# A change to a kernel

A Trainium2 kernel in raw Bass. Each change is traced through the code before it is run; then its result is given, and at the end why.

## The inputs

From the reference program:

~~~python
kernel_name = 'mk_conv_attn_hybrid_d4_conv_nhwc384_r4_16881e'
~~~

The reference program's inputs, by name, type and shape:

~~~text
x: float32 [16, 16, 16, 96]
L0_conv_ln1_w: float32 [96]
L0_conv_ln1_b: float32 [96]
L0_conv_qkv_w: float32 [96, 288]
L0_conv_qkv_b: float32 [288]
L0_conv_proj_w: float32 [96, 96]
L0_conv_proj_b: float32 [96]
L0_conv_rpb_table: float32 [225, 12]
L0_conv_ln2_w: float32 [96]
L0_conv_ln2_b: float32 [96]
L0_conv_mlp_w1: float32 [96, 384]
L0_conv_mlp_b1: float32 [384]
L0_conv_mlp_w2: float32 [384, 96]
L0_conv_mlp_b2: float32 [96]
L1_conv_n1_g: float32 [96]
L1_conv_n1_b: float32 [96]
L1_conv_w_in: float32 [96, 192]
L1_conv_b_in: float32 [192]
L1_conv_k_conv: float32 [3, 3, 1, 192]
L1_conv_on_g: float32 [192]
L1_conv_on_b: float32 [192]
L1_conv_w_out: float32 [192, 96]
L1_conv_b_out: float32 [96]
L1_conv_n2_g: float32 [96]
L1_conv_n2_b: float32 [96]
L1_conv_w1: float32 [96, 384]
L1_conv_b1: float32 [384]
L1_conv_w2: float32 [384, 96]
L1_conv_b2: float32 [96]
L2_attn_Wqkv: float32 [96, 1152]
L2_attn_Wproj: float32 [384, 96]
L2_attn_bproj: float32 [96]
L2_ffn_W1: float32 [384, 96]
L2_ffn_b1: float32 [384]
L2_ffn_W2: float32 [96, 384]
L2_ffn_b2: float32 [96]
L3_attn_Wk: float32 [96, 96]
L3_attn_Wq: float32 [96, 96]
L3_attn_Wv: float32 [96, 96]
L3_attn_Wp: float32 [96, 96]
L3_attn_bp: float32 [96]
L3_ffn_gate_w: float32 [96, 4]
L3_ffn_gate_b: float32 [4]
L3_ffn_w1: float32 [4, 96, 384]
L3_ffn_b1: float32 [4, 384]
L3_ffn_w2: float32 [4, 384, 96]
L3_ffn_b2: float32 [4, 96]
~~~

## The kernel

This version passes the check below. Parts that the changes do not touch are left out, as marked.

~~~python
from contextlib import ExitStack
import numpy as np
import concourse.bass as bass
from concourse import mybir
F32 = mybir.dt.float32
BF16 = mybir.dt.bfloat16
ALU = mybir.AluOpType
ACT = mybir.ActivationFunctionType
AX = mybir.AxisListType
P = 128
IMAGES = 16
SIDE = 16
TOK = SIDE * SIDE
C = 96
TILES = IMAGES * TOK // P
HID = 4 * C
KH = HID // P
LN_EPS = 1e-5
WS = 8
WTOK = WS * WS
H0 = 12
D0 = C // H0
CI = 2 * C
# ... lines 24 to 27 left out
GRID = SIDE + 2
GROUPS = 5
GIMG = IMAGES // GROUPS
GT = 2 * GIMG
# ... lines 32 to 34 left out
def after(eng, sem, count):
    if not isinstance(count, int) or count > 0:
        eng.wait_ge(sem, count)
def alone(eng, k):
    eng.wait_ge(k.started, 1)
def pairs(eng, steps, body):
    for s in range(2):
        body(s, s, s == 0)
    with eng.Fori(1, steps // 2) as g:
        for s in range(2):
            body(g * 2 + s, s, False)
class Core:
# ... lines 47 to 50 left out
    def sb(self, name, shape, dt=F32, ctx=None):
        return (ctx or self.ctx).enter_context(self.nc.sbuf_tensor(name, shape, dt))
    def sems(self, prefix, names):
        self.sem[prefix] = {n: self.nc.alloc_semaphore(name=f"{prefix}_{n}") for n in names.split()}
        self.live += self.sem[prefix].values()
        return self.sem[prefix]
# ... lines 57 to 71 left out
def in_turn(steps, body):
    for n in range(steps):
        body(n, n % 2, n == 0, n == steps - 1)
# ... lines 75 to 79 left out
def halves(pe, out, weights, moving, **flags):
    for i in range(2):
        columns = slice(64 * i, 64 * i + 64)
        last = pe.matmul(out[columns], weights[:, columns], moving, **flags)
    return last
# ... lines 85 to 88 left out
def normalise(pool, k, s, n, count, y, bias, free, tiles=None):
# ... lines 90 to 95 left out
    mean = tiles_of(k.MV, tiles, count)[:, :, 0:1]
# ... lines 97 to 110 left out
def next_first_step(pool, k, s, steps):
    count, bias = k.next_norm
    pool.wait_ge(s["mv"], 4)
    normalise(pool, k, s, steps, count, k.Y[0][:, 0:count, :], bias, steps, 0)
def add_new(dve, k, s, n, count, new):
    x = tiles_of(k.X, n * count, count)
    dve.tensor_tensor(x, x, new, ALU.add).then_inc(s["x"], 1)
def statistics(dve, k, s, n, count, unrolled=True):
    alone(dve, k)
    dve.wait_ge(s["x"], n + 1)
    after(dve, s["mv"], n)
    for t in range(count):
        last = dve.bn_stats(k.stats[:, t, :], k.X[:, bass.ds(n * count + t, 1), :])
    last.then_inc(s["bn"], 1)
    alone(dve, k)
    dve.wait_ge(s["bn"], n + 1)
    if unrolled:
        for t in range(count):
            last = dve.bn_aggr(k.MV[:, n * count + t, :], k.stats[:, t, :])
        last.then_inc(s["mv"], 1)
        return
    for t in range(count):
        last = dve.bn_aggr(k.aggr[:, t, :], k.stats[:, t, :])
    last.then_inc(s["ag"], 1)
    dve.wait_ge(s["ag"], n + 1)
    dve.tensor_copy(tiles_of(k.MV, n * count, count), k.aggr[:, 0:count, :]).then_inc(s["mv"], 1)
def add_and_stats(dve, k, s, n, count, new):
    add_new(dve, k, s, n, count, new)
    statistics(dve, k, s, n, count)
LN_SEMS = "var centred rstd y xb x bn ag mv "
# ... lines 141 to 143 left out
def setup(k, bank, a):
    nc = k.nc
    s = k.sems("set", "x0 x1 x2 x3 w wr pad ones bv bvwp bp cst bias bn ag mv")
    sb = k.sb
    k.X = sb("X", [P, TILES, C])
    k.MV = sb("MV", [P, TILES, 2])
    k.ident = sb("ident", [P, P])
# ... lines 151 to 154 left out
    k.ones = sb("ones", [P, P])
# ... lines 156 to 160 left out
    k.hT = [sb(f"hT{i}", [C, 512]) for i in range(2)]
    loads, table_loads = [], []
    def weight(name, shape, src, dst=None):
# ... lines 164 to 184 left out
    for wx in range(2):
        for qy in range(WS):
            src = bass.AP(tensor=table.tensor, offset=qy * span * H0, ap=[[H0, WS], [span * H0, WS], [1, WS * H0]])
            p0 = wx * WTOK + qy * WS
            table_loads.append((bias0r[p0:p0 + WS].rearrange("q (y x) h -> q y (x h)", y=WS), src))
    def mlp(p, g, b, w1, b1, w2, b2):
        return dict(g=column(p + "g", g), b=column(p + "b", b), w1=weight(p + "w1", [C, HID], w1),
                    b1=weight(p + "b1", [P, KH], b1.rearrange("(k p) -> p k", p=P)),
                    w2=weight(p + "w2", [P, KH, C], w2.rearrange("(k p) c -> p k c", p=P)), b2=row(p + "b2", b2))
# ... lines 194 to 196 left out
    first, loads = loads, k.late
# ... lines 198 to 200 left out
    k.win = sb("w_in", [C, 2 * P])
# ... lines 202 to 204 left out
    k.kconv, k.wout = sb("k_conv", [P, 2, 9]), sb("w_out", [P, 2, C])
    k.stack2 = weight("stack2", [P, CI - P], a["stack2"])
    for j, p0, channels in ((0, 0, slice(0, P)), (1, 0, slice(P, CI)), (1, CI - P, slice(P, CI))):
        rows = slice(p0, p0 + channels.stop - channels.start)
# ... lines 209 to 213 left out
    k.mixer = weight("mixer", [P, 2, TOK], a["mixer"].rearrange("(j p) t -> p j t", p=P))
    k.mlp1 = mlp("m1", a["L1_conv_n2_g"], a["L1_conv_n2_b"], a["L1_conv_w1"], a["L1_conv_b1"],
                 a["L1_conv_w2"], a["L1_conv_b2"])
    wide = [C, PAIRS2, 2, 64]
    k.wq2, k.wk2 = sb("w_q2", wide), sb("w_k2", wide)
    for part, t in enumerate((k.wq2, k.wk2)):
# ... lines 220 to 226 left out
    k.bp2 = row("w_bp2", a["L2_attn_bproj"])
# ... lines 228 to 246 left out
    k.g76, k.g19 = HID // GROUPS, C // GROUPS
    k.less1, k.less2 = sb("f_less1", [k.g76, GROUPS, C]), sb("f_less2", [k.g19, GROUPS, HID])
    k.part = sb("f_part", [P, 2, GROUPS])
    k.mean = sb("f_mean", [P, 2, GROUPS])
    k.f1 = weight("f_w1", [k.g76, GROUPS, C], a["L2_ffn_W1"][0:GROUPS * k.g76, :].rearrange("(g o) c -> o g c", g=GROUPS))
    k.f2 = weight("f_w2", [k.g19, GROUPS, HID], a["L2_ffn_W2"][0:GROUPS * k.g19, :].rearrange("(g o) c -> o g c", g=GROUPS))
    def x_load(eng, image):
        src = a["x"].rearrange("b (y i) w d -> (i w) (b y) d", i=WS)
# ... lines 255 to 272 left out
        pool.tensor_copy(k.bias0[:].rearrange("p h k -> p k h"), bias0r[:, ::-1, :]).then_inc(s["bias"], 1)
# ... lines 274 to 282 left out
        for dst, src in first:
            act.dma_start(dst, src, allow_slow_non_contiguous=True).then_inc(s["w"], 16)
        for dst, src in table_loads:
# ... lines 286 to 301 left out
        last = dve.bn_stats(k.stats[:, 6 + t, :], k.X[:, 2 * i + t, None, :])
# ... lines 303 to 305 left out
        last = dve.bn_aggr(k.MV[:, 2 * i + t, :], k.stats[:, 6 + t, :])
    last.then_inc(s["mv"], 1)
def window_attention(k, bank, begin):
    nc = k.nc
    s = k.sems("wa", LN_SEMS + "late init pad bq T hT qk q kx vp v sc add mx sub exp pt pte av rec a oT oTe pj")
    with ExitStack() as ctx:
        def sb(name, shape, dt=F32):
            return k.sb("wa_" + name, shape, dt, ctx)
# ... lines 314 to 324 left out
        rec = sb("rec", [P, H0 // 2, 2, 1])
        A = [sb(f"a{i}", [P, 2, C]) for i in range(2)]
        AT = sb("at", [C, TOK])
        scale = float(D0) ** -0.5
        with nc.Block() as block:
# ... lines 330 to 358 left out
            def _(pe):
# ... lines 360 to 378 left out
                def scores(u):
# ... lines 380 to 385 left out
                    for w in range(2):
                        o = (2 * t + w) * WTOK
                        for g in range(3):
                            rows = slice(32 * g, 32 * g + 32)
# ... lines 390 to 413 left out
                def outputs_t(n):
                    pe.wait_ge(s["a"], 2 * n + 2)
                    pe.wait_ge(s["hT"], min(n + 5, IMAGES))
                    for t in range(2):
                        rows = bank[0][0:C, t * P:(t + 1) * P].rearrange("p (i v c) -> p v i c", i=WS, v=2)
# ... lines 419 to 455 left out
            def _(act):
# ... lines 457 to 477 left out
                def values(n):
                    act.wait_ge(s["vp"], n + 1)
                    after(act, s["av"], 2 * n - 6)
                    for half in range(2):
                        rows = slice(half * WTOK, (half + 1) * WTOK)
                        src = bank[1][rows, 0:4 * C].rearrange("p (v j i d) -> p v j i d", v=4, i=2, d=D0)
# ... lines 484 to 505 left out
            def _(dve):
                def heads_out(u):
                    n, t = u // 2, u % 2
                    dve.wait_ge(s["av"], u + 1)
# ... lines 510 to 512 left out
                    dve.reciprocal(rec[:], o[:, :, 16:18, None]).then_inc(s["rec"], 1)
                    dve.wait_ge(s["rec"], u + 1)
                    dve.tensor_tensor(A[n % 2][:, t, :].rearrange("p (j i d) -> p j i d", j=H0 // 2, i=2),
                                      o[:, :, 0:16].rearrange("p j (i d) -> p j i d", i=2),
                                      rec[:].broadcast_to([P, H0 // 2, 2, D0]), ALU.mult).then_inc(s["a"], 1)
                def residual(n):
                    dve.wait_ge(s["pj"], n + 1)
                    dve.wait_ge(s["xb"], n + 1)
                    add_new(dve, k, s, n, 2, bank[0][:, 0:2 * C].rearrange("p (t c) -> p t c", t=2))
                def keys_by_head(n):
                    dve.wait_ge(s["qk"], n + 1)
                    after(dve, s["sc"], 2 * n - 2)
                    dve.scalar_tensor_tensor(out=kx[n % 2][:], in0=bank[1][0:C, None, TOK:2 * TOK].broadcast_to([C, G4, TOK]),
                                             scalar=k.bk0[:], in1=k.headmask[:, :, None].broadcast_to([C, G4, TOK]),
                                             op0=ALU.add, op1=ALU.mult).then_inc(s["kx"], 1)
                def maxima(u):
                    dve.wait_ge(s["add"], u + 1)
                    dve.tensor_reduce(mx[u % 4][:, :, 0], S[u % 4][:], AX.X, ALU.max).then_inc(s["mx"], 1)
                def biased_scores(u):
                    x = S[u % 4]
                    dve.wait_ge(s["sc"], u + 1)
                    if u == 0:
                        dve.wait_ge(k.sem["set"]["bias"], 1)
                    after(dve, s["pt"], 2 * u - 6)
                    dve.tensor_tensor(x[:].rearrange("p (g j) k -> p g (j k)", g=3), k.banks[:, 3:6, 0:G4 * WTOK],
                                      k.bias0[:].rearrange("p (g j) k -> p g (j k)", g=3), ALU.add).then_inc(s["add"], 1)
# ... lines 539 to 542 left out
                last.then_inc(s["init"], 1)
                dve.wait_ge(s["init"], 1)
# ... lines 545 to 551 left out
                for u in range(FIRST, LAST + 1):
                    n, odd = u // 2, u % 2 == 1
                    if not odd and 0 <= n - 3 < IMAGES:
                        residual(n - 3)
# ... lines 556 to 558 left out
                        keys_by_head(n + 1)
                    if 0 <= u < HALVES:
                        biased_scores(u)
                        maxima(u)
                    if odd and 0 <= n - 3 < IMAGES:
# ... lines 564 to 572 stand in the diff
        with nc.Block() as block:
            @block.gpsimd
            def _(pool):
                k.clear_retired()
                def body(n, slot, first):
                    normalise(pool, k, s, n, 4, k.Y[slot][:, 0:4, :], w["b2"], n - 1)
                pairs(pool, steps, body)
# ... lines 580 to 588 stand in the diff
                                          start=(j == 0), stop=(j == KH - 1))
                    last.then_inc(s["down"], 1)
                def body(n, slot, first):
                    pe.wait_ge(s["y"], n + 1)
                    after(pe, s["hT"], n)
                    for t in range(4):
                        last = pe.transpose(bank[6][0:C, t * P:(t + 1) * P], k.Y[slot][:, t, :], k.ident[:])
                    last.then_inc(s["T"], 1)
                    if not first:
                        down(n - 1, 1 - slot)
                    pe.wait_ge(s["hT"], n + 1)
# ... lines 600 to 606 stand in the diff
                def body(n, slot, first):
                    after(act, s["down"], n - 1)
                    for j in range(KH):
                        act.wait_ge(s["up"], KH * n + j + 1)
                        act.activation(G[slot][:, j, :], bank[3 * slot + j][:], ACT.Gelu, bias=w["b1"][:, j:j + 1]).then_inc(s["gelu"], 1)
                pairs(act, steps, body)
            @block.vector
            def _(dve):
                def residual(n):
                    dve.wait_ge(s["down"], n + 1)
# ... lines 617 to 629 stand in the diff
    s = k.sems("cm", LN_SEMS + "z T hT in p taps acc1 conv ct loc mix bn2 ag2 va2 rs2 of2 z2 zT zTe out diag init")
    with ExitStack() as ctx:
        def sb(name, shape, dt=F32):
            return k.sb("cm_" + name, shape, dt, ctx)
        NARROW = CI - P
        part = (P, NARROW)
        grid = [sb(f"g{i}", [P, 2, GRID, GRID]) for i in range(2)]
        acc = [sb(f"acc{i}", [P, TOK]) for i in range(2)]
        acc1 = sb("accb", [P, TOK])
        diag = sb("diag", [P, 6, NARROW])
# ... lines 640 to 647 stand in the diff
            def _(pool):
                k.clear_retired()
# ... lines 650 to 655 stand in the diff
                pool.wait_ge(s["init"], 1)
                low, high = slice(0, NARROW), slice(NARROW, P)
                column = k.kconv[:, 1, :].rearrange("p (y x) -> p x y", x=3)
                for i in range(2):
                    pool.tensor_tensor(diag[low, 3 * i:3 * i + 3, :], k.stack2[low, None, :].broadcast_to([NARROW, 3, NARROW]),
                                       column[low, 2 * i, :, None].broadcast_to([NARROW, 3, NARROW]), ALU.mult).then_inc(s["diag"], 1)
                pool.tensor_tensor(diag[high, 0:3, :], k.stack2[high, None, :].broadcast_to([NARROW, 3, NARROW]),
                                   column[high, 1, :, None].broadcast_to([NARROW, 3, NARROW]), ALU.mult).then_inc(s["diag"], 1)
                pool.memset(diag[high, 3:6, :], 0.0).then_inc(s["diag"], 1)
                pool.wait_ge(s["diag"], 4)
                def rstd2(n):
                    pool.wait_ge(s["ag2"], n + 1)
                    after(pool, s["z2"], n)
                    pool.tensor_tensor(v2[:], ag2[:, :, 1:2], k.eps[:, 0:2, :], ALU.add).then_inc(s["va2"], 1)
                    pool.tensor_scalar(m2[:, :, 0], ag2[:, :, 0], -1.0, 0.0, ALU.mult, ALU.add).then_inc(s["va2"], 1)
                    pool.wait_ge(s["va2"], 2 * n + 2)
                    pool.tensor_tensor(r2[:], v2[:], k.minus_half[:, 0:2, :], ALU.pow).then_inc(s["rs2"], 1)
                    pool.wait_ge(s["rs2"], n + 1)
                    pool.tensor_tensor(o2[:], m2[:], r2[:], ALU.mult).then_inc(s["of2"], 1)
# ... lines 675 to 681 left out
            @block.tensor
            def _(pe):
                def mix(n):
                    pe.wait_ge(s["loc"], n + 1)
# ... lines 686 to 708 stand in the diff
                    after(pe, s["hT"], n)
                    for t in range(2):
                        last = pe.transpose(bank[0][0:C, t * P:(t + 1) * P], k.Y[slot][:, t, :], k.ident[:])
                    last.then_inc(s["T"], 1)
                def widen(n, slot):
# ... lines 714 to 720 stand in the diff
                    after(pe, s["acc1"], n)
                    for i in range(6):
                        y, single = i % 3, i // 3
                        last = pe.matmul(bank[3][64 * (i % 2):64 * (i % 2) + 64, 0:TOK], diag[:, i, :],
                                         grid[slot][:, 1, y:y + SIDE, 2 * single:2 * single + SIDE],
# ... lines 726 to 732 stand in the diff
                        tok = slice(t * P, (t + 1) * P)
                        pe.transpose(bank[2][:, t * CI:t * CI + P], acc[slot][:, tok], k.ident[:])
                        last = pe.matmul(bank[2][:, t * CI + P:(t + 1) * CI], acc1[:, tok], k.stack2[:], start=True, stop=True)
                    last.then_inc(s["ct"], 1)
# ... lines 737 to 758 stand in the diff
                def zt(n):
                    act.wait_ge(s["zT"], n + 1)
                    after(act, s["out"], n)
                    for j in range(2):
                        n_rows = part[j]
                        last = act.activation(ZT[0:n_rows, j, :, :], bank[5][0:n_rows, j * 2 * P:(j + 1) * 2 * P].rearrange("p (t q) -> p t q", t=2),
                                              ACT.Identity, bias=k.onb[0:n_rows, j:j + 1], scale=k.ong[0:n_rows, j:j + 1])
                    last.then_inc(s["zTe"], 1)
                def tokens(n, slot):
                    act.wait_ge(s["T"], n + 1)
                    after(act, s["in"], n - 1)
                    act.activation(k.hT[slot][:, 0:TOK], bank[0][0:C, 0:TOK], ACT.Identity, bias=k.b3[:], scale=k.g3[:]).then_inc(s["hT"], 1)
                def normalised(n):
# ... lines 772 to 783 stand in the diff
                                              ACT.Identity, bias=k.bin[rows, j:j + 1])
# ... lines 785 to 808 stand in the diff
                    dve.wait_ge(s["mix"], n + 1)
                    after(dve, s["va2"], 2 * n)
                    for t in range(2):
                        last = dve.bn_stats(st2[:, t, :], mixed[n % 2][:, t * CI:(t + 1) * CI])
                    last.then_inc(s["bn2"], 1)
                    alone(dve, k)
                    dve.wait_ge(s["bn2"], n + 1)
                    for t in range(2):
                        last = dve.bn_aggr(ag2[:, t, :], st2[:, t, :])
                    last.then_inc(s["ag2"], 1)
# ... lines 819 to 861 stand in the diff
        A = [sb(f"a{i}", [P, PAIRS2, TOK]) for i in range(2)]
        B = [sb(f"b{i}", [P, PAIRS2, TOK]) for i in range(2)]
        V = [sb(f"v{i}", [P, 2, H2, 64]) for i in range(2)]
        E = [sb(f"e{i}", [P, 2, 2, TOK]) for i in range(4)]
        ET = [sb(f"et{i}", [P, 2, 2, TOK]) for i in range(2)]
        NM = [sb(f"nm{i}", [P, 2, 2]) for i in range(4)]
        SU = [sb(f"su{i}", [P, 2, 2]) for i in range(4)]
        RC = [sb(f"rc{i}", [P, 2, 2, 1]) for i in range(4)]
        OT = [sb(f"ot{i}", [P, PAIRS2, TOK]) for i in range(2)]
        scale = float(D2) ** -0.5
        GROUPS2 = 2 * IMAGES
        CYCLES = GROUPS2 + 2
        FILL = (4, 5, 6, 4)
        def turned(v, i):
            return bank[FILL[2 * (v % 2) + i]].rearrange("p (c q) -> p c q", c=2)
        with nc.Block() as block:
# ... lines 878 to 886 stand in the diff
                    pool.wait_ge(s["rec"], v + 1)
                    e = E[v % 4][:].rearrange("p i c q -> p (i c) q")
# ... lines 889 to 902 stand in the diff
                def scores(v):
                    n, p, b = v // PAIRS2, v % PAIRS2, 2 * (v % 2)
                    if p == 0:
                        pe.wait_ge(s["ea"], 4 * n + 2)
                        pe.wait_ge(s["ed"], 2 * n + 2)
                    after(pe, s["exp"], v - 1)
                    for c in range(2):
                        for i in range(2):
                            rows = slice(64 * i, 64 * i + 64)
                            last = pe.matmul(bank[b + i][:, c * TOK:(c + 1) * TOK], A[n % 2][rows, p, c * P:(c + 1) * P],
                                             B[n % 2][rows, p, :], start=True, stop=True)
                    last.then_inc(s["sc"], 1)
                def tokens(m, c):
                    pe.wait_ge(s["y"], m + 1)
                    after(pe, s["ot"], c - 1)
                    for t in range(2):
                        last = pe.transpose(bank[7][0:C, t * P:(t + 1) * P], k.Y[m % 2][:, t, :], k.ident[:])
                    last.then_inc(s["T"], 1)
                def turn(v, i):
                    c, f = v // 2 + 1, 2 * (v % 2) + i
                    m = (c - 1) // 2 + 1
                    pe.wait_ge(s["nrm"], v + 1)
                    if f == 0 and c % 2 == 1:
                        pe.wait_ge(s["ea"], 4 * m + 1 if m < IMAGES else 4 * m)
                    elif f == 0:
                        after(pe, s["x"], (c - 1) // 2)
                        pe.wait_ge(s["eta"], 2 * c - 2)
                    elif f == 1 and c % 2 == 1:
                        if m < IMAGES:
                            pe.wait_ge(s["ed"], 2 * m + 1)
                        else:
                            pe.wait_ge(s["ea"], 4 * m - 1)
                    elif f == 1:
                        if m < IMAGES:
                            pe.wait_ge(s["ed"], 2 * m + 2)
                        pe.wait_ge(s["etd"], 2 * c - 3)
                    elif f == 2 and c % 2 == 1:
                        pe.wait_ge(s["ea"], 4 * m)
                    elif f == 2:
                        if m < IMAGES:
                            pe.wait_ge(s["ea"], 4 * m + 2)
                        pe.wait_ge(s["etd"], 2 * c - 2)
                    else:
                        pe.wait_ge(s["eta"], 2 * c - 1)
# ... lines 947 to 949 left out
                    last.then_inc(s["et"], 1)
                def project(m, j, b):
# ... lines 952 to 957 left out
                    last.then_inc(s["pj"], 1)
                def out(n):
                    pe.wait_ge(s["ot"], 2 * n + 2)
                    for t in range(2):
                        for p in range(PAIRS2):
                            last = halves(pe, bank[4][:, t * C:(t + 1) * C], OT[n % 2][:, p, t * P:(t + 1) * P], k.wp2[:, p, :],
                                          start=(p == 0), stop=(p == PAIRS2 - 1))
                    last.then_inc(s["out"], 1)
# ... lines 966 to 1022 left out
            def _(act):
                def exps(v):
# ... lines 1025 to 1028 left out
                    for i in range(2):
                        for c in range(2):
                            last = act.activation(E[v % 4][:, i, c, :], bank[b + i][:, c * TOK:(c + 1) * TOK], ACT.Exp,
                                                  bias=NM[v % 4][:, i, c:c + 1], accum_out=SU[v % 4][:, i, c:c + 1])
# ... lines 1033 to 1041 left out
                def project(m, j, b):
# ... lines 1043 to 1049 left out
                    else:
                        after(act, s["av"], 2 * (m - 1))
                        act.activation(V[m % 2][:, j - 4, :, 0:D2], bank[b][:, 0:H2 * D2].rearrange("p (h d) -> p h d", d=D2), ACT.Copy).then_inc(s["ea"], 1)
# ... lines 1053 to 1055 left out
                act.wait_ge(s["init"], 1)
# ... lines 1057 to 1079 left out
            def _(dve):
                def maxima(v):
                    b = 2 * (v % 2)
                    dve.wait_ge(s["sc"], v + 1)
                    after(dve, s["exp"], v - 3)
                    dve.tensor_reduce(NM[v % 4][:], k.banks[:, b:b + 2, :].rearrange("p i (c q) -> p i c q", c=2),
                                      AX.X, ALU.max, negate=True).then_inc(s["nm"], 1)
                def inverse(v):
                    dve.wait_ge(s["exp"], v + 1)
                    after(dve, s["nrm"], v - 3)
                    dve.reciprocal(RC[v % 4][:, :, :, 0], SU[v % 4][:]).then_inc(s["rec"], 1)
                def turned_out(v, i):
                    dve.wait_ge(s["et"], 2 * v + i + 1)
                    after(dve, s["av"], v // 2)
                    dve.tensor_copy(ET[v % 2][:, i, :, :], turned(v, i)).then_inc(s["etd"], 1)
                def project(m, j, b):
                    dve.wait_ge(s["pj"], 6 * m + j + 1)
                    after(dve, s["sc"], PAIRS2 * (m - 1))
                    if j == 1:
                        dve.tensor_scalar(A[m % 2][:, 2:4, :], bank[b][:].rearrange("p (a b) -> p a b", a=2), scale, None, ALU.mult).then_inc(s["ed"], 1)
                    else:
                        dve.tensor_copy(B[m % 2][:, 0:2, :], bank[b][:].rearrange("p (a b) -> p a b", a=2)).then_inc(s["ed"], 1)
                def heads_out(g):
                    n, h = g // 2, g % 2
                    dve.wait_ge(s["av"], g + 1)
                    after(dve, s["out"], n - 1)
                    dve.tensor_copy(OT[n % 2][:, 2 * h:2 * h + 2, :], bank[7].rearrange("p (u q) -> p u q", u=2)).then_inc(s["ot"], 1)
                def residual(n):
# ... lines 1108 to 1121 stand in the diff
                    n, m = c // 2, c // 2 + 1
                    even, turning = c % 2 == 0, 1 <= c <= GROUPS2
                    if 0 <= c - 2 < GROUPS2:
                        heads_out(c - 2)
                    if c < GROUPS2:
# ... lines 1127 to 1133 left out
                    if c < GROUPS2:
                        inverse(2 * c)
                    if even and m < IMAGES:
                        project(m, 1, 5)
                    if not even and n >= 1:
                        residual(n - 1)
                    if c < GROUPS2:
# ... lines 1141 to 1151 stand in the diff
        return k.sb("bf_" + name, shape, dt, ctx)
    w1T = sb("w1T", [C, HID])
    w2T = sb("w2T", [P, KH, C])
    hT = sb("hT", [C, GT * P])
    H = [sb(f"H{i}", [P, KH, GT * P]) for i in range(2)]
    Z = sb("Z", [P, GT, C])
    am, ar, cc = sb("am", [P, 2]), sb("ar", [P, 2]), sb("cc", [P, 2, 4])
    half = GT * P // 2
    def scales(dve, i, g, src, done):
        dve.wait_ge(s[src], g + 1)
        dve.tensor_scalar(cc[:, i, 3:4], ar[:, i:i + 1], EPS_Q, None, ALU.add).then_inc(s[f"top{i}"], 1)
        dve.wait_ge(s[f"top{i}"], g + 1)
        dve.reciprocal(cc[:, i, 0:1], cc[:, i, 3:4]).then_inc(s[f"inv{i}"], 1)
        dve.tensor_scalar(cc[:, i, 1:2], cc[:, i, 3:4], (QB - EPS_Q) / QB, None, ALU.mult)
        dve.tensor_scalar(cc[:, i, 2:3], cc[:, i, 3:4], -(QB - EPS_Q) / QB, None, ALU.mult)
        dve.wait_ge(s[f"inv{i}"], g + 1)
        dve.tensor_scalar(cc[:, i, 0:1], cc[:, i, 0:1], QB, None, ALU.mult).then_inc(s[done], 1)
    def gpsimd(pool):
# ... lines 1170 to 1174 left out
        for g in range(GROUPS):
# ... lines 1176 to 1178 left out
    def tensor(pe):
        def up(g):
            pe.wait_ge(s["hT"], g + 1)
            for j in range(KH):
                for i in range(2):
                    u = 2 * j + i
                    after(pe, s["h"], 6 * g + u - 3)
                    halves(pe, bank[2 + u % 4][:, 0:half], w1T[:, j * P:(j + 1) * P], hT[:, i * half:(i + 1) * half], start=True, stop=True).then_inc(s["up"], 1)
        def down(g):
            pe.wait_ge(s["gelu"], KH * (g + 1))
# ... lines 1189 to 1194 left out
            last.then_inc(s["down"], 1)
        def tokens(g):
# ... lines 1197 to 1200 left out
            last.then_inc(s["T"], 1)
# ... lines 1202 to 1311 left out
def causal_attention(k, bank, ctx, nxt):
    s = k.sem["ca"]
    prev = k.sem["bf"]
    NJ = 4
# ... lines 1316 to 1319 left out
    def sb(name, shape, dt=F32):
        return k.sb("ca_" + name, shape, dt, ctx)
    A = [sb(f"a{i}", [P, R]) for i in range(2)]
    B = [sb(f"b{i}", [P, R]) for i in range(2)]
    V = [sb(f"v{i}", [P, 2 * H3, NJ, 2 * D3]) for i in range(2)]
    Z = [sb(f"z{i}", [P, 2, P]) for i in range(2)]
# ... lines 1326 to 1331 left out
    causalT = sb("ct", [P, P], BF16)
# ... lines 1333 to 1336 left out
    def cols(h, lo, hi):
# ... lines 1338 to 1437 left out
        def out(n, i):
            if i == 0:
                if n == NG - 1:
                    pe.wait_ge(k.sem["ex"]["gate"], 1)
                pe.wait_ge(s["ote"], H3 * (n + 1))
                pe.wait_ge(s["otr"], min(H3 * (n + 1) + 1, UNITS // 2))
            for g in range(3 * i, 3 * i + 3):
                for j in range(NJ):
                    last = pe.matmul(bank[4 + j][0:C, 0:TOK], k.wp3[strip(j), g, :],
                                     OT[n % 2][strip(j)].rearrange("p (t g) -> p g t", g=H3)[:, g, :], start=(g == 0), stop=(g == H3 - 1))
            if i == 1:
                last.then_inc(s["pj"], 1)
# ... lines 1450 to 1535 left out
    def scalar(act):
# ... lines 1537 to 1545 left out
        def project(m, q, b):
# ... lines 1547 to 1551 left out
            src = bank[b][:].rearrange("p (g t) -> p g t", g=2)
# ... lines 1553 to 1562 left out
        def out(n):
            act.wait_ge(s["pj"], n + 1)
            after(act, s["bt"], 2 * n)
            for j in range(NJ):
                act.activation(OC[:, j, :], bank[4 + j][0:C, 0:TOK], ACT.Copy).then_inc(s["oc"], 1)
# ... lines 1568 to 1602 left out
    def vector(dve):
# ... lines 1604 to 1633 left out
        def residual(n, half):
            dve.wait_ge(s["bt"], 2 * n + half + 1)
            dve.wait_ge(s["xb"], n + 1)
            add_new(dve, k, s, 2 * n + half, 4, bank[6 + half][:, 0:4 * C].rearrange("p (t c) -> p t c", t=4))
# ... lines 1638 to 1667 left out
def experts(k, bank, ctx, out):
    s = k.sem["ex"]
    prev = k.sem["ca"]
    steps = TILES // 4
# ... lines 1672 to 1675 left out
    def sb(name, shape, dt=F32):
        return k.sb("ex_" + name, shape, dt, ctx)
# ... lines 1678 to 1686 left out
    def gpsimd(pool):
        def bias(n, slot):
# ... lines 1689 to 1711 left out
        for n, slot, first, last in order:
# ... lines 1713 to 1716 left out
    def tensor(pe):
# ... lines 1718 to 1731 left out
        def up(n, e, slot):
# ... lines 1733 to 1736 left out
        def down(n, e):
# ... lines 1738 to 1754 left out
        for n, slot, first, last in order:
# ... lines 1756 to 1788 left out
        for n, slot, first, last in order:
# ... lines 1790 to 1796 left out
    def vector(dve):
# ... lines 1798 to 1807 left out
        def top2(n, slot):
# ... lines 1809 to 1824 left out
            dve.tensor_reduce(rank[:], gt[:], AX.X, ALU.add).then_inc(s["gate"], 1)
            dve.wait_ge(s["gate"], GATE * n + 11)
            dve.tensor_scalar(rank[:], rank[:], 2.0, None, ALU.is_lt).then_inc(s["gate"], 1)
            dve.wait_ge(s["gate"], GATE * n + 12)
            dve.tensor_tensor(w[:], w[:], rank[:], ALU.mult).then_inc(s["gate"], 1)
            dve.wait_ge(s["gate"], GATE * n + 13)
            dve.tensor_reduce(one[:, :, 0], w[:], AX.X, ALU.add).then_inc(s["gate"], 1)
            dve.wait_ge(s["gate"], GATE * n + 14)
            dve.tensor_scalar(one[:], one[:], 1e-9, None, ALU.add).then_inc(s["gate"], 1)
# ... lines 1834 to 1836 left out
            dve.tensor_tensor(w[:], w[:], one[:].broadcast_to(full), ALU.mult).then_inc(s["gate"], 1)
        def accumulate(n, e, slot):
# ... lines 1839 to 1842 left out
            dve.wait_ge(s["down"], u + 1)
            after(dve, s["acc"], 4 * u)
            for t in range(4):
                x = k.X[:, bass.ds(n * 4 + t, 1), :]
                dve.scalar_tensor_tensor(out=x, in0=bank[4 + e % 2][:, None, t * C:(t + 1) * C], scalar=L[slot][:, t, e:e + 1],
                                         in1=x, op0=ALU.mult, op1=ALU.add).then_inc(s["acc"], 1)
# ... lines 1849 to 1852 left out
        for n, slot, first, last in order:
            if not first:
                accumulate(n - 1, EXPERTS - 1, 1 - slot)
            accumulate(n, 0, slot)
            if not last and not first:
                logits(n + 1, 1 - slot)
            accumulate(n, 1, slot)
            if not last:
                logits(1, 1) if first else top2(n + 1, 1 - slot)
            accumulate(n, 2, slot)
            if first:
                top2(1, 1)
        accumulate(steps - 1, EXPERTS - 1, 1)
    def sync(sp):
        dst = out.rearrange("b (y i) c d -> (i c) (b y) d", y=2)
        for n in range(steps):
            sp.wait_ge(s["acc"], 4 * EXPERTS * (n + 1))
            sp.dma_start(dst[:, 4 * n:4 * n + 4, :], k.X[:, 4 * n:4 * n + 4, :]).then_inc(s["st"], 16)
        sp.wait_ge(s["st"], 16 * steps)
    return Stage(gpsimd, tensor, scalar, vector, sync)
def build(nc, a, out):
    with ExitStack() as ctx:
        k = Core(nc, ctx)
        k.banks = ctx.enter_context(nc.psum_tensor("bank", [P, 8, 512], F32))
# ... lines 1877 to 1883 stand in the diff
            k.end_phase()
        with ExitStack() as own:
            for name, sems in (("bf", BF_SEMS), ("ca", CA_SEMS), ("ex", EX_SEMS)):
                k.sems(name, sems)
# ... lines 1888 to 1909 left out
def constants():
    f = np.float32
    decay, gain = 0.6, 0.4
    d = np.abs(np.arange(SIDE)[:, None] - np.arange(SIDE)[None, :])
    scan = gain * decay ** d * (1 + (d == 0))
    eye = np.eye(SIDE)
    mixer = np.eye(TOK) + 0.25 * (np.kron(eye, scan) + np.kron(scan, eye))
# ... lines 1917 to 1939 left out
~~~

## The check

Each version is built for the chip and then run in the instruction-level simulator with its race detector on. The run must end, and the outputs must be finite and agree with the reference within bounds. A version can fail by a data race, a semaphore race, a deadlock, NaN or inf, wrong values, a read of memory that it has not written, or a refusal by the build. The simulator fills memory that was never written with NaN and refuses most reads of bytes that still belong to an earlier tile. The race detector takes semaphore waits and drains, with what follows from them, as order. Queue order serves between TensorE's matmuls and transposes, except in the row-tile case below; on another engine it does not order a compute instruction's write after an earlier compute instruction's read, whatever the distance. It also counts as data races, when nothing orders them, two engines on one PSUM bank and 32-partition quadrant, reads included; two matmuls from different row tiles of one tiling mode into one bank and quadrant; and two Pool instructions in which different Q7 cores both read or both write the same 16 partitions, the cores being counted from each operand's start partition. A wait on an engine's compute instruction covers its earlier compute instructions. Most reads of SBUF or PSUM bytes last written under another tensor's name are refused, padding included.

## Change 1, to the kernel above

~~~diff
--- before.py
+++ after.py
@@ -564,9 +564,9 @@
                         statistics(dve, k, s, n - 3, 2)
                     if odd and 3 <= n + 4 < IMAGES:
                         image_stats(dve, k, k.sem["set"], n + 4)
-def mlp(k, bank, prefix, w):
+def mlp(k, bank, prefix, w, signs=False):
     nc = k.nc
-    s = k.sems(prefix, LN_SEMS + "T hT up gelu down")
+    s = k.sems(prefix, LN_SEMS + "T hT up gelu down" + (" sum total mean less sign" if signs else ""))
     steps = TILES // 4
     with ExitStack() as ctx:
         G = [k.sb(f"{prefix}_G{i}", [P, KH, 512], F32, ctx) for i in range(2)]
@@ -580,9 +580,15 @@
                 next_first_step(pool, k, s, steps)
             @block.tensor
             def _(pe):
+                def totals():
+                    pe.wait_ge(s["sum"], 2)
+                    pe.matmul(bank[7][:, 4 * C:4 * C + 2 * GROUPS], k.ones[:], k.part[:].rearrange("p i g -> p (i g)"),
+                              start=True, stop=True).then_inc(s["total"], 1)
                 def down(n, slot):
+                    after(pe, s["x"], n)
+                    if signs and n == 1:
+                        totals()
                     pe.wait_ge(s["gelu"], KH * (n + 1))
-                    after(pe, s["x"], n)
                     for t in range(4):
                         for j in range(KH):
                             last = halves(pe, bank[7][:, t * C:(t + 1) * C], G[slot][:, j, t * P:(t + 1) * P], w["w2"][:, j, :],
@@ -600,7 +606,8 @@
                     after(pe, s["gelu"], KH * (n - 1))
                     for j in range(KH):
                         halves(pe, bank[3 * slot + j], w["w1"][:, j * P:(j + 1) * P], k.hT[slot][:], start=True, stop=True).then_inc(s["up"], 1)
-                pairs(pe, steps, body)
+                for n in range(steps):
+                    body(n, n % 2, n == 0)
                 down(steps - 1, 1)
             @block.scalar
             def _(act):
@@ -617,13 +624,38 @@
                     dve.wait_ge(s["xb"], n + 1)
                     add_new(dve, k, s, n, 4, bank[7][:, 0:4 * C].rearrange("p (t c) -> p t c", t=4))
                     statistics(dve, k, s, n, 4, unrolled=False)
+                def sums():
+                    for i, (rows, t) in enumerate(((k.g76, k.f1), (k.g19, k.f2))):
+                        dve.tensor_reduce(k.part[0:rows, i, :], t[:], AX.X, ALU.add).then_inc(s["sum"], 1)
+                def means():
+                    dve.wait_ge(s["total"], 1)
+                    dve.wait_ge(s["down"], 1)
+                    for i, (rows, cols) in enumerate(((k.g76, C), (k.g19, HID))):
+                        dve.tensor_scalar(k.mean[:, i, :], bank[7][:, 4 * C + i * GROUPS:4 * C + (i + 1) * GROUPS], 1.0 / (rows * cols), None,
+                                          ALU.mult).then_inc(s["mean"], 1)
+                def signs_of(g):
+                    both = ((0, k.g76, k.f1, k.less1), (1, k.g19, k.f2, k.less2))
+                    dve.wait_ge(s["mean"], 2)
+                    for i, rows, t, less in both:
+                        dve.tensor_scalar(less[:, g, :], t[:, g, :], k.mean[0:rows, i, g:g + 1], None, ALU.is_lt).then_inc(s["less"], 1)
+                    dve.wait_ge(s["less"], 2 * g + 2)
+                    for i, rows, t, less in both:
+                        dve.scalar_tensor_tensor(out=t[:, g, :], in0=t[:, g, :], scalar=k.mean[0:rows, i, g:g + 1], in1=less[:, g, :],
+                                                 op0=ALU.is_gt, op1=ALU.subtract).then_inc(s["sign"], 1)
                 def body(n, slot, first):
                     dve.wait_ge(s["T"], n + 1)
                     after(dve, s["up"], KH * (n - 1))
                     dve.tensor_scalar(k.hT[slot][:], bank[6][0:C, :], w["g"][:], w["b"][:], ALU.mult, ALU.add).then_inc(s["hT"], 1)
+                    if signs and first:
+                        sums()
+                    if signs and n == 1:
+                        means()
                     if not first:
                         residual(n - 1)
-                pairs(dve, steps, body)
+                    if signs and 2 <= n < 2 + GROUPS:
+                        signs_of(n - 2)
+                for n in range(steps):
+                    body(n, n % 2, n == 0)
                 residual(steps - 1)
 def conv_mixer(k, bank):
     nc = k.nc
@@ -640,8 +672,9 @@
         loc = sb("loc", [P, 2, CI])
         st2, ag2 = sb("st2", [P, 2, 6]), sb("ag2", [P, 2, 2])
         v2, r2, m2, o2 = (sb(f"{name}2", [P, 2, 1]) for name in "vrmo")
-        Z = sb("z", [P, 2, CI])
+        Z = sb("z", [P, 2, 2 * P])
         ZT = sb("zT", [P, 2, 2, P])
+        TAPS = 2 * 9
         mixed = (bank[7], bank[4])
         with nc.Block() as block:
             @block.gpsimd
@@ -650,6 +683,8 @@
                 def norm(n, slot):
                     normalise(pool, k, s, n, 2, k.Y[slot][:, 0:2, :], k.bout, n - 1)
                 norm(0, 0)
+                pool.memset(Z[:, :, CI:2 * P], 0.0)
+                pool.memset(ZT[:, 1, :, :], 0.0)
                 for i in range(2):
                     last = pool.memset(grid[i][:], 0.0)
                 last.then_inc(s["init"], 1)
@@ -686,23 +721,23 @@
                     after(pe, s["z2"], n - 1)
                     for t in range(2):
                         for j in range(2):
-                            last = pe.matmul(mixed[n % 2][:, t * CI:(t + 1) * CI], k.mixer[:, j, t * P:(t + 1) * P], loc[:, j, :],
-                                             start=(j == 0), stop=(j == 1))
+                            last = halves(pe, mixed[n % 2][:, t * CI:(t + 1) * CI], k.mixer[:, j, t * P:(t + 1) * P], loc[:, j, :],
+                                          start=(j == 0), stop=(j == 1))
                     last.then_inc(s["mix"], 1)
                 def back(n):
                     pe.wait_ge(s["z2"], n + 1)
                     after(pe, s["zTe"], n)
                     for j in range(2):
                         for t in range(2):
-                            last = pe.transpose(bank[5][0:part[j], (2 * j + t) * P:(2 * j + t + 1) * P], Z[:, t, j * P:j * P + part[j]], k.ident[:])
+                            last = pe.transpose(bank[5][:, (2 * j + t) * P:(2 * j + t + 1) * P], Z[:, t, j * P:(j + 1) * P], k.ident[:])
                     last.then_inc(s["zT"], 1)
                 def out(n):
                     pe.wait_ge(s["zTe"], n + 1)
                     after(pe, s["x"], n)
                     for t in range(2):
                         for j in range(2):
-                            last = pe.matmul(bank[6][:, t * C:(t + 1) * C], ZT[0:part[j], j, t, :], k.wout[0:part[j], j, :],
-                                             start=(j == 0), stop=(j == 1))
+                            last = halves(pe, bank[6][:, t * C:(t + 1) * C], ZT[:, j, t, :], k.wout[:, j, :],
+                                          start=(j == 0), stop=(j == 1))
                     last.then_inc(s["out"], 1)
                 def tokens(n, slot):
                     pe.wait_ge(s["y"], n + 1)
@@ -714,7 +749,7 @@
                     pe.wait_ge(s["hT"], n + 1)
                     after(pe, s["p"], n)
                     for j in range(2):
-                        last = pe.matmul(bank[1][:, j * TOK:(j + 1) * TOK], k.win[:, j * P:(j + 1) * P], k.hT[slot][:, 0:TOK], start=True, stop=True)
+                        last = halves(pe, bank[1][:, j * TOK:(j + 1) * TOK], k.win[:, j * P:(j + 1) * P], k.hT[slot][:, 0:TOK], start=True, stop=True)
                     last.then_inc(s["in"], 1)
                 def taps(n, slot):
                     pe.wait_ge(s["p"], n + 1)
@@ -726,7 +761,7 @@
                                          start=(i < 2), stop=(i > 3), skip_group_check=True)
                     last.then_inc(s["taps"], 1)
                 def conv_t(n, slot):
-                    pe.wait_ge(s["conv"], 9 * (n + 1))
+                    pe.wait_ge(s["conv"], TAPS * (n + 1))
                     pe.wait_ge(s["acc1"], n + 1)
                     after(pe, s["loc"], n)
                     for t in range(2):
@@ -737,22 +772,22 @@
                 tokens(0, 0)
                 widen(0, 0)
                 pe.wait_ge(s["diag"], 4)
-                for n in range(IMAGES + 2):
+                for n in range(IMAGES + 3):
                     slot = n % 2
+                    if 1 <= n <= IMAGES:
+                        conv_t(n - 1, 1 - slot)
                     if n + 1 < IMAGES:
                         tokens(n + 1, 1 - slot)
+                    if n >= 3:
+                        back(n - 3)
                     if 1 <= n <= IMAGES:
                         mix(n - 1)
-                    if n >= 2:
-                        back(n - 2)
                     if n < IMAGES:
                         taps(n, slot)
                     if n + 1 < IMAGES:
                         widen(n + 1, 1 - slot)
-                    if n >= 2:
-                        out(n - 2)
-                    if n < IMAGES:
-                        conv_t(n, slot)
+                    if n >= 3:
+                        out(n - 3)
             @block.scalar
             def _(act):
                 act.wait_ge(s["init"], 1)
@@ -772,12 +807,12 @@
                     act.wait_ge(s["of2"], n + 1)
                     after(act, s["zT"], n)
                     for t in range(2):
-                        last = act.activation(Z[:, t, :], mixed[n % 2][:, t * CI:(t + 1) * CI], ACT.Identity, bias=o2[:, t, :], scale=r2[:, t, :])
+                        last = act.activation(Z[:, t, 0:CI], mixed[n % 2][:, t * CI:(t + 1) * CI], ACT.Identity, bias=o2[:, t, :], scale=r2[:, t, :])
                     last.then_inc(s["z2"], 1)
                 def widened(n, slot):
                     act.wait_ge(s["in"], n + 1)
                     after(act, s["taps"], n - 1)
-                    after(act, s["conv"], 9 * (n - 1))
+                    after(act, s["conv"], TAPS * (n - 1))
                     for rows, j, x in ((slice(0, P), 0, 1), (slice(0, NARROW), 1, 1), (slice(NARROW, P), 1, 0)):
                         last = act.activation(grid[slot][rows, j, 1:1 + SIDE, x:x + SIDE],
                                               bank[1][rows, j * TOK:(j + 1) * TOK].rearrange("p (i c) -> p i c", c=SIDE),
@@ -785,24 +820,24 @@
                     last.then_inc(s["p"], 1)
                 tokens(0, 0)
                 widened(0, 0)
-                for n in range(IMAGES + 2):
+                for n in range(IMAGES + 3):
                     slot = n % 2
-                    if n >= 2:
-                        normalised(n - 2)
+                    if 1 <= n <= IMAGES:
+                        act.wait_ge(s["ct"], n)
+                        after(act, s["mix"], n - 1)
+                        act.activation(loc[:], bank[2][:, 0:2 * CI].rearrange("p (t c) -> p t c", t=2), ACT.Copy).then_inc(s["loc"], 1)
                     if n + 1 < IMAGES:
                         tokens(n + 1, 1 - slot)
-                    if n >= 2:
-                        zt(n - 2)
+                    if n >= 3:
+                        zt(n - 3)
+                    if 2 <= n <= IMAGES + 1:
+                        normalised(n - 2)
                     if n < IMAGES:
                         act.wait_ge(s["taps"], n + 1)
                         after(act, s["ct"], n)
                         act.activation(acc1[:], bank[3][:, 0:TOK], ACT.Copy).then_inc(s["acc1"], 1)
                     if n + 1 < IMAGES:
                         widened(n + 1, 1 - slot)
-                    if n < IMAGES:
-                        act.wait_ge(s["ct"], n + 1)
-                        after(act, s["mix"], n)
-                        act.activation(loc[:], bank[2][:, 0:2 * CI].rearrange("p (t c) -> p t c", t=2), ACT.Copy).then_inc(s["loc"], 1)
             @block.vector
             def _(dve):
                 def norm2(n):
@@ -819,43 +854,38 @@
                 def residual(n):
                     dve.wait_ge(s["out"], n + 1)
                     dve.wait_ge(s["xb"], n + 1)
-                    add_and_stats(dve, k, s, n, 2, bank[6][:, 0:2 * C].rearrange("p (t c) -> p t c", t=2))
-                def body(n, slot, first, last):
+                    add_new(dve, k, s, n, 2, bank[6][:, 0:2 * C].rearrange("p (t c) -> p t c", t=2))
+                def body(n, slot):
                     dve.wait_ge(s["p"], n + 1)
                     after(dve, s["ct"], n - 1)
-                    o = acc[slot][:].rearrange("p (i c) -> p i c", c=SIDE)
+                    o = acc[slot][:].rearrange("p (h i c) -> p h i c", h=2, c=SIDE)
                     for tap in range(9):
-                        if tap == 1 and n >= 3:
-                            residual(n - 3)
-                        if tap == 4 and not first:
+                        if tap == 1 and n >= 4:
+                            residual(n - 4)
+                        if tap == 3 and n >= 4:
+                            statistics(dve, k, s, n - 4, 2)
+                        if tap == 6 and n >= 1:
                             norm2(n - 1)
                         y, x = divmod(tap, 3)
-                        src = grid[slot][:, 0, y:y + SIDE, x:x + SIDE]
                         kk = k.kconv[:, 0, tap:tap + 1]
-                        if tap == 0:
-                            dve.tensor_scalar(o, src, kk, None, ALU.mult).then_inc(s["conv"], 1)
-                        else:
-                            after(dve, s["conv"], 9 * n + tap)
-                            dve.scalar_tensor_tensor(out=o, in0=src, scalar=kk, in1=o, op0=ALU.mult, op1=ALU.add).then_inc(s["conv"], 1)
-                in_turn(IMAGES, body)
-                residual(IMAGES - 3)
-                norm2(IMAGES - 1)
-                residual(IMAGES - 2)
-                residual(IMAGES - 1)
-def centre_weights(pool, k, s):
-    pool.wait_ge(s["sum"], 2)
-    pool.partition_all_reduce(k.mean[:].rearrange("p i g -> p (i g)"), k.part[:].rearrange("p i g -> p (i g)"), P,
-                              bass.bass_isa.ReduceOp.add).then_inc(s["total"], 1)
-    pool.wait_ge(s["total"], 1)
-    for i, (n, w, cols) in enumerate(((k.g76, k.f1, C), (k.g19, k.f2, HID))):
-        pool.tensor_scalar(k.mean[:, i, :], k.mean[:, i, :], 1.0 / (n * cols), 0.0, ALU.mult, ALU.add).then_inc(s["mean"], 1)
-    pool.wait_ge(s["mean"], 2)
-    for i, (n, w, cols) in enumerate(((k.g76, k.f1, C), (k.g19, k.f2, HID))):
-        pool.tensor_tensor(w[:], w[:], k.mean[0:n, i, :, None].broadcast_to([n, GROUPS, cols]), ALU.subtract).then_inc(s["centre"], 1)
-        pool.wait_ge(s["centre"], i + 1)
+                        for h in range(2):
+                            top = y + h * SIDE // 2
+                            src = grid[slot][:, 0, top:top + SIDE // 2, x:x + SIDE]
+                            if tap == 0:
+                                dve.tensor_scalar(o[:, h], src, kk, None, ALU.mult).then_inc(s["conv"], 1)
+                            else:
+                                dve.wait_ge(s["conv"], TAPS * n + 2 * tap + h - 1)
+                                dve.scalar_tensor_tensor(out=o[:, h], in0=src, scalar=kk, in1=o[:, h], op0=ALU.mult, op1=ALU.add).then_inc(s["conv"], 1)
+                for n in range(IMAGES):
+                    body(n, n % 2)
+                for n in range(IMAGES - 4, IMAGES):
+                    if n == IMAGES - 3:
+                        norm2(IMAGES - 1)
+                    residual(n)
+                    statistics(dve, k, s, n, 2)
 def full_attention(k, bank):
     nc = k.nc
-    s = k.sems("fa", LN_SEMS + "sum total mean centre less sign init T hT pj ea ed sc nm exp rec nrm et eta etd av ot out")
+    s = k.sems("fa", LN_SEMS + "init T hT pj ea ed sc nm exp rec nrm et eta etd av ot out")
     with ExitStack() as ctx:
         def sb(name, shape, dt=F32):
             return k.sb("fa_" + name, shape, dt, ctx)
@@ -878,9 +908,6 @@
             @block.gpsimd
             def _(pool):
                 k.clear_retired()
-                for t in V:
-                    last = pool.memset(t[:], 0.0)
-                last.then_inc(s["init"], 1)
                 def norm(m):
                     normalise(pool, k, s, m, 2, k.Y[m % 2][:, 0:2, :], k.bp2, m - 1)
                 def probabilities(v):
@@ -889,14 +916,15 @@
                     r = RC[v % 4][:].rearrange("p i c o -> p (i c) o")
                     pool.tensor_tensor(e, e, r.broadcast_to([P, 4, TOK]), ALU.mult).then_inc(s["nrm"], 1)
                 norm(0)
+                for t in V:
+                    last = pool.memset(t[:], 0.0)
+                last.then_inc(s["init"], 1)
                 norm(1)
                 for c in range(GROUPS2):
                     if c % 2 == 0 and c // 2 + 2 < IMAGES:
                         norm(c // 2 + 2)
                     for u in range(2):
                         probabilities(2 * c + u)
-                    if c == 6:
-                        centre_weights(pool, k, s)
                 next_first_step(pool, k, s, IMAGES)
             @block.tensor
             def _(pe):
@@ -1108,14 +1136,6 @@
                     dve.wait_ge(s["out"], n + 1)
                     dve.wait_ge(s["xb"], n + 1)
                     add_new(dve, k, s, n, 2, bank[4][:, 0:2 * C].rearrange("p (t c) -> p t c", t=2))
-                def signs(g):
-                    dve.wait_ge(s["centre"], 2)
-                    for w, less in ((k.f1, k.less1), (k.f2, k.less2)):
-                        dve.tensor_scalar(less[:, g, :], w[:, g, :], 0.0, None, ALU.is_lt).then_inc(s["less"], 1)
-                    dve.wait_ge(s["less"], 2 * g + 2)
-                    for w, less in ((k.f1, k.less1), (k.f2, k.less2)):
-                        dve.scalar_tensor_tensor(out=w[:, g, :], in0=w[:, g, :], scalar=0.0, in1=less[:, g, :],
-                                                 op0=ALU.is_gt, op1=ALU.subtract).then_inc(s["sign"], 1)
                 project(0, 1, 5)
                 project(0, 2, 6)
                 for c in range(CYCLES):
@@ -1141,11 +1161,6 @@
                         inverse(2 * c + 1)
                     if not even and n >= 1:
                         statistics(dve, k, s, n - 1, 2)
-                    if c in (1, 2):
-                        rows, w = ((k.g76, k.f1), (k.g19, k.f2))[c - 1]
-                        dve.tensor_reduce(k.part[0:rows, c - 1, :], w[:], AX.X, ALU.add).then_inc(s["sum"], 1)
-                    if GROUPS2 - GROUPS <= c < GROUPS2:
-                        signs(c - GROUPS2 + GROUPS)
 def binary_ffn(k, bank, ctx, nxt):
     s = k.sem["bf"]
     def sb(name, shape, dt=F32):
@@ -1877,7 +1892,7 @@
         bank = [k.banks[:, i, :] for i in range(8)]
         begin = setup(k, bank, a)
         phases = ((window_attention, (begin,), None), (mlp, ("ml0", k.mlp0), (4, k.mlp0["b2"])), (conv_mixer, (), (2, k.bout)),
-                  (mlp, ("ml1", k.mlp1), (4, k.mlp1["b2"])), (full_attention, (), (2, k.bp2)))
+                  (mlp, ("ml1", k.mlp1, True), (4, k.mlp1["b2"])), (full_attention, (), (2, k.bp2)))
         for i, (phase, more, norm) in enumerate(phases):
             k.next_norm = phases[i + 1][2] if phase is not full_attention else (GT, None)
             phase(k, bank, *more)
~~~

### Trace

1. Hunks in order.
 - `mlp` gains `signs`, with five more semaphores.
 - `down` waits on `x` first. At n == 1 `totals` runs a matmul into bank 7 columns 384..393.
 - `pairs` becomes a Python loop for PE and DVE; Pool and ACT keep `pairs`.
 - DVE gains `sums`, `means`, `signs_of` over `k.part`, `k.mean`, `k.f1`, `k.f2`, `k.less1`, `k.less2`.
 - conv_mixer: `Z` grows to [P,2,256] with zeroed padding. `ZT[:,1]` is zeroed. `mix`, `out` and `widen` use `halves`, and `back` is full width.
 - PE and ACT loops run to IMAGES+3 with a new order.
 - Each DVE tap is split into two halves (TAPS = 18). Residual moves one image later.
 - `centre_weights` and the fa signs go away. The V memset moves after `norm(0)`.
 - `build` passes True for ml1.

2. `totals`: k.ones is [P,P], the moving operand k.part viewed as [P,10], the output [128,10] in bank 7, 384..393, inside 512. `sums` writes part rows 0..75 (g76 = 384//5 = 76) and 0..18 (g19 = 19). The other rows must be zero; `centre_weights` reduced all 128 rows too, and part is allocated in setup. Its memset is in left-out lines, but the old all-reduce read the same 128 rows under the same name, so those bytes were written and zero.

3. Is `totals` ordered in bank 7? PE at body n=2 calls down(1): `after(pe, s["x"], 1)` waits for add_new(0) to have read bank 7. Then the wait on `sum` 2, then the matmul. DVE at body n=1 runs `means()` before `residual(0)`: it waits `total` ≥ 1. But `total` comes from down(1), which waits `x` ≥ 1, and `x` 1 comes from residual(0), after `means()` on DVE. That would be a cycle if n in down and body meet that way, so the calls are counted exactly.
 - PE body(n) calls `down(n - 1, 1 - slot)`. body(1): down(0): `after(x, 0)` is no wait; `n == 1` false. body(2): down(1): waits x ≥ 1; then totals.
 - DVE body(0): sums. body(1): hT 2, then `if signs and n == 1: means()`, which waits `total` ≥ 1 and `down` ≥ 1, and only then `residual(0)`, which does add_new(0) and increments `x`.

4. Could `x` reach 1 otherwise? `x` in this prefix comes from `add_new` alone: `.then_inc(s["x"], 1)`, called only in residual(0) first. LN_SEMS names are fresh per prefix through `k.sems(prefix, ...)`. Is there a pre-increment of `x`? `after(dve, s["mv"], n)` and `dve.wait_ge(s["x"], n + 1)` in statistics(n) assume that `x` is n+1 after add_new(n), so no bias.
 `after` with count 1 is an int > 0, so it does wait. The only `total` increment in ml1 is the one in `totals`.

5. Is n in `down` the step index? `def down(n, slot)` with `pe.wait_ge(s["gelu"], KH * (n + 1))` and the final `down(steps - 1, 1)`: yes. The diff moves the wait as `after(pe, s["x"], n)` first, then `if signs and n == 1: totals()`. So the first `totals` call sits in body(2), behind x ≥ 1.ACT's `pairs` supplies gelu only, so nothing there releases either side.

6. Following that to the stop, on ml1 with steps = 32 // 4 = 8.
 - PE: body(0) does T 1 and up; body(1) does T 2, down(0) gives `down` = 1, waits hT 2, up.
 - DVE: body(1) writes hT 2, then `means()` blocks at `dve.wait_ge(s["total"], 1)`.
 - PE body(2): needs `y` 3, which Pool provides if its inputs are ready; `after(pe, s["hT"], 2)` is met. It transposes, then down(1) blocks at `x` ≥ 1.
 - `x` is 0 until residual(0), which stands behind `means()`. DVE waits for PE and PE for DVE: a cycle on every schedule. If Pool does not supply `y` 3, PE stops even earlier and the result is the same.

7. Is something met earlier, in ml0 or conv_mixer? ml0 has signs False; moving the `x` wait ahead of the gelu wait leaves both conditions, and the Python loops give the same n and slot as `pairs`.

8. conv_mixer waits, middle trip n = 5.
 - PE: conv_t(4) needs conv 90 = 18·5, from DVE body(4). ACT loc needs ct 5, then PE mix(4) needs loc 5.
 - DVE body(5): norm2(4) needs mix 5. residual(1) needs out 2, given in PE trip 4 by out(1).
 - PE back(2) needs z2 3, given by normalised(2) in ACT trip 4, whose of2 3 follows norm2(2) in DVE body 3.
 All supplied from earlier or concurrent trips. First trip: conv_t(0) in trip 1 needs conv 18. Last trips: n = 18 gives back(15) and out(15), with norm2(15) standing before residual(13), so z2 16 arrives in ACT trip 17.

9. conv_mixer data. Tap chains: tap 1, half 0 waits 18n+1, which is tap 0 half 0; half 1 waits 18n+2. Halves write disjoint rows. `mix(n)` waits z2 n-1, so the bank of image n-2 has been read by both DVE and ACT. `loc` is overwritten after mix n-1. The new Z and ZT padding is written by Pool before the `init` increment, whose wait in ACT covers the earlier memsets; PE reads Z only after z2. `wout` rows 64..127 of j = 1 meet zeroed ZT: ACT writes ZT[0:64, 1], and the memset zeroes the rest. Whether wout's upper rows are written lies in lines left out (209..213).

10. full_attention: the removed `centre` and `sum` waits go with their increments; `init` still comes before ACT's V writes, and norm(0) does not depend on it. The consumers of the signs are in left-out lines, and come after the stop in any case.

11. Weighing: the cycle in ml1 between `means()` (needs `total`) and `down(1)` (needs `x` 1) holds on every schedule and rests on printed lines alone. The printed parts of earlier phases show no fault; the unseen wout rows are the one open point before it. Forecast: the run stops in the second MLP with DVE and PE waiting on each other.

Verdict before the run: it deadlocks (chance of passing: 3 in 100).

### Result

The version deadlocked.

~~~text
DeadlockException: Deadlock detected!
simulate(): machine quiescent with 6 timeline(s) still parked — deadlock:
  Core 0: DVE waits for PE, PE waits for DVE.
  The program has branches, so an instruction said to be still to come may never run.
  Core 0: DVE is stuck at I-6581 (EventSemaphore, just before kernel.py:634): ml1_total (Sem133) is 0 and must be >= 1. PE I-6255 (Matmult, kernel.py:585) would add 1, but comes 1 instruction after I-6254, where PE is stuck.
  Core 0: PE is stuck at I-6254 (EventSemaphore, just before kernel.py:585): ml1_x (Sem155) is 0 and must be >= 1. DVE I-6586 (TensorTensor, kernel.py:117) would add 1, but comes 4 instructions after I-6581, where DVE is stuck; 7 more instructions would add to it.
  Core 0: SP is stuck at I-6786 (EventSemaphore): barrier_Pool_Activation_PE_DVE_SP_release (Sem97) is 0 and must be >= 1. PL I-6789 (EventSemaphore, just before kernel.py:60) would add 4, but comes 21 instructions after I-16964, where PL is stuck; 3 more instructions would add to it.
  Core 0: ACT is stuck at I-6544 (Activation, kernel.py:618): ml1_up (Sem161) is 6 and must be >= 7. PE I-6284 (Matmult, kernel.py:83) would add 1, but comes 28 instructions after I-6254, where PE is stuck; 17 more instructions would add to it.
  Core 0: PL is stuck at I-16964 (FusedRegOps, just before kernel.py:101): ml1_T (Sem159) is 3 and must be >= 4. PE I-6294 (Matmult, kernel.py:601) would add 1, but comes 37 instructions after I-6254, where PE is stuck; 4 more instructions would add to it.
~~~

## Trying a fix

Steps 3 to 6 found it: `ml1_total` (0, needs 1) parks DVE at I-6581, and `ml1_x` (0, needs 1) parks PE at I-6254, one instruction before the matmul in `totals`. That matmul must be issued before the `x` wait, which must still guard `down(1)`.

~~~diff
--- before.py
+++ after.py
@@ -586,7 +586,7 @@
                               start=True, stop=True).then_inc(s["total"], 1)
                 def down(n, slot):
-                    after(pe, s["x"], n)
                     if signs and n == 1:
                         totals()
+                    after(pe, s["x"], n)
                     pe.wait_ge(s["gelu"], KH * (n + 1))
                     for t in range(4):
~~~

`sum` 2 comes from DVE `body(0)`, so `totals` can run. DVE reads bank 7 only after `total` and `down` reach 1, and `down(1)` writes only after `x` 1, which covers the reads in `means`. No bank race follows. What remains is what the stop may have hidden: the zero rows of `k.part`, resting on left-out lines. Passing is likely. Chance of passing: 84 in 100.

The patched version passed the check.

The run confirms that the cycle is gone and that the bank accesses and values pass; the patched version was not run on a chip. The patch cures the fault, and `down(1)` still waits for `x`. No part of the change is given up. The first `must` is too strong. The cycle would also go if `means` came after `residual(0)` in DVE `body(1)`; it would then need order against `down(1)`, for example by waiting for `down` 2, since `down(1)` could otherwise write bank 7 while it reads. The other hunks were not tested alone.

## Why change 1 failed

The deciding rule comes from the code and the message: each engine takes its own stream in order, and two waits never end when every increment that each needs stands behind the other.

Before the change `centre_weights` took the totals on Pool, from sums that DVE had made in cycles 1 and 2. DVE first waited for `centre` in cycle 27, and to supply it Pool needed nothing from behind that wait.

A chip would hang too: the Trainium skill's page on debugging hangs names an unsatisfiable set of semaphore waits as a usual cause.

The trace in hindsight. Steps 3 to 6 decided it, by setting the trip of `totals` against that of `means`. Step 6 left open whether Pool supplies `y` 3; `ml1_T` at 3 shows that PE's third transposes ran. Step 2 rested on left-out lines for the unwritten rows of `k.part`, and step 9 left the upper rows of `k.wout` open. Both stand unchanged in the patched version, which passed, so neither is a fault under the check.

To carry over. When a change makes one engine wait for a result that another produces inside its step loop, write down the trip in which each call falls on each engine. Then check that nothing the producer waits for stands behind that new wait in the consumer's own stream.
